# A change to a kernel

A Trainium2 kernel in raw Bass. Each change is traced through the code before it is run; then its result is given, and at the end why.

## The inputs

From the reference program:

~~~python
kernel_name = 'mk_cond_resid_d4_seqx_r2_8cd747'
~~~

The reference program's inputs, by name, type and shape:

~~~text
x: float32 [8, 512, 512]
cond_1024: float32 [8, 512]
mask_Bx1x1xS_ff0: float32 [8, 1, 1, 512]
L0_cond_w_W: float32 [1024, 1024]
L0_cond_w_b: float32 [1024]
L0_cond_wx_W: float32 [512, 512]
L0_cond_wx_b: float32 [512]
L0_cond_wh_W: float32 [512, 512]
L0_cond_wh_b: float32 [512]
L1_cond_Wx: float32 [512, 512]
L1_cond_Wh: float32 [512, 512]
L1_cond_b: float32 [512]
L2_cond_Wx: float32 [512, 512]
L2_cond_Wh: float32 [512, 512]
L2_cond_b: float32 [512]
L3_cond_c_attn_w: float32 [512, 1536]
L3_cond_c_attn_b: float32 [1536]
L3_cond_c_proj_w: float32 [512, 512]
L3_cond_c_proj_b: float32 [512]
L3_cond_uk_w: float32 [512, 512]
L3_cond_uk_b: float32 [512]
L3_cond_uv_w: float32 [512, 512]
L3_cond_uv_b: float32 [512]
~~~

## The kernel

This version passes the check below. Parts that the changes do not touch are left out, as marked.

~~~python
from contextlib import ExitStack
import concourse.bass as bass
from concourse import mybir
F32 = mybir.dt.float32
ALU = mybir.AluOpType
ACT = mybir.ActivationFunctionType
AX = mybir.AxisListType
P = 128
B, T, D = 8, 512, 512
KC = D // P
CH = 16
NCH = T // CH
N = CH * B
G0 = 3 * KC
XW = G0 + KC
SLOTS = 2
LAG12 = [CH + 2, 2 * (CH + 2)]
STEPS = T + LAG12[1]
HR = 2 * CH
XR = 4
# ... lines 21 to 25 left out
BIAS_AT = {}
_at = 0
for _name, _n in BIAS_ROWS:
    BIAS_AT[_name] = _at
    _at += _n
NBIAS = _at
def layers_of(n):
    return [l for l in range(2) if 0 <= n - LAG12[l] < T]
# ... lines 34 to 42 left out
def sum_of(n):
    m, t = divmod(n, CH)
    layer = {0: 0, 2: 1, 4: 2}.get(t)
# ... lines 46 to 51 stand in the diff
        out.append(out[-1] + per_step(n))
    return out
# ... lines 54 to 59 left out
def clear_signals(nc, mem):
    nc.all_engine_barrier(sems_to_clear=mem.sem_range)
def columns_of(rows, j):
    return rows.rearrange("p g (q j r) -> p j g q r", q=KC, j=KC)[:, j]
def scan(nc, mem, sems, a):
    s = sems
    X, h0, h12, xw0, xw12, stage = mem.X, mem.h0, mem.h12, mem.xw0, mem.xw12, mem.stage
    n12 = counts(lambda n: int(bool(layers_of(n))))
    nfill = counts(lambda n: len(fills_of(n)))
    nsum = counts(lambda n: int(sum_of(n) is not None))
    summed = {}
    for n in range(STEPS + 1):
# ... lines 72 to 77 stand in the diff
        return h0[:, n // CH % SLOTS, :, n % CH, :]
    def x_chunk(c):
        return X[:, :, :, c * CH:(c + 1) * CH]
    with nc.Block(no_gpsimd_drain=True) as block:
        @block.sync
        def _(sp):
            def load_tile(i):
                b, tc = tiles[i]
                if i >= XR:
                    sp.wait_ge(s.x_turned, i - XR + 1)
                sp.dma_start(mem.xrows[:, i % XR, :], a["x"][b, tc * P:(tc + 1) * P, :]).then_inc(s.x_in[i % XR], 16)
            def load_layer(l):
                for dst, src in ((mem.wx[l], a[f"L{l}_Wx"]), (mem.wh12[:, l - 1, :, :], a[f"L{l}_Wh"])):
                    sp.dma_start(dst[:, :, :], src.rearrange("(k p) n -> p k n", p=P)).then_inc(s.layer_in[l - 1], 16)
            for i in range(len(tiles)):
                load_tile(i)
                if i == XR - 1:
                    load_layer(1)
                if i == 2 * XR - 1:
# ... lines 97 to 106 stand in the diff
                if n:
                    pe.wait_ge(s.h0_new, n)
                state = h0_at(n - 1) if n else mem.h0_first
                for k in range(KC):
                    for j in range(KC):
                        mm = pe.matmul(mem.ps0[32 * j:32 * j + B, 0:2 * P],
# ... lines 113 to 137 left out
            def fills(n):
                if n >= 2 and nfill[n - 1]:
                    pe.wait_ge(s.fill_kept, nfill[n - 1])
                for f, (layer, c, g) in enumerate(fills_of(n)):
# ... lines 142 to 153 left out
                    mm.then_inc(s.fill_done, 1)
            def turn_tile(i):
                pe.wait_ge(s.x_in[i % XR], 16 * (i // XR + 1))
                if i >= 2:
                    pe.wait_ge(s.x_kept, i - 1)
                for k in range(KC):
# ... lines 160 to 165 stand in the diff
                if layers_of(n):
                    main12(n)
                if fills_of(n):
# ... lines 169 to 174 stand in the diff
                act.wait_ge(s.pre12, n12[n] + 1)
                ls = layers_of(n)
# ... lines 177 to 187 left out
            for n in range(STEPS + 1):
                if n and layers_of(n - 1):
                    tanh12(n - 1)
                if n and tile_of(n - 1) is not None:
# ... lines 192 to 194 left out
                    nc.scalar.copy(X[:, :, b, tc * P:(tc + 1) * P],
                                   mem.xps[i % 2][:, :].rearrange("p (k t) -> p k t", k=KC)).then_inc(s.x_kept, 1)
                if n % CH == 3 and n // CH + 1 < NCH:
                    c = n // CH + 1
                    if c * CH >= P:
                        act.wait_ge(s.x_kept, B * (c * CH // P))
                    act.wait_ge(s.fill_done, nfill[n])
                    nc.scalar.copy(mem.first[:, :, :].rearrange("p k (t b) -> p k t b", b=B),
# ... lines 203 to 208 stand in the diff
                ls = layers_of(n)
# ... lines 210 to 214 left out
                turned = mem.tp12[:, 0:2 * apart].rearrange("p (l x) -> p l x", l=2)[:, :, 0:P].rearrange("p l (q c) -> p l q c", q=KC)
                at = [(n - LAG12[l]) for l in range(2)]
# ... lines 217 to 260 left out
            def step0(n):
# ... lines 262 to 286 left out
                nc.vector.tensor_tensor(mem.held0[:, :, :], mem.gates0[:, KC:2 * KC, :],
                                        state, ALU.mult).then_inc(s.held0, 1)
                dve.wait_ge(s.tanh0, n + 1)
                nc.vector.scalar_tensor_tensor(out=mem.fresh0[:, :, :], in0=mem.gates0[:, KC:2 * KC, :],
                                               scalar=1.0, in1=mem.tanh0[:, :, :],
                                               op0=ALU.subtract, op1=ALU.mult).then_inc(s.fresh0, 1)
                dve.wait_ge(s.fresh0, n + 1)
# ... lines 294 to 299 stand in the diff
                if n and fills_of(n - 1):
# ... lines 301 to 303 left out
                if n and n < T and n % CH == 0:
                    dve.wait_ge(s.fill_kept, nfill[n])
                if n and n % CH == LAG12[0] % CH and n12[n]:
# ... lines 307 to 312 stand in the diff
    loads = []
    for k in range(KC):
        rows = slice(k * P, (k + 1) * P)
# ... lines 316 to 318 left out
    for k in range(KC):
        rows = slice(k * P, (k + 1) * P)
# ... lines 321 to 325 left out
    with nc.Block(no_gpsimd_drain=True) as block:
        @block.sync
        def _(sp):
            for q, (b, tc) in enumerate(tiles):
                if q == XR:
                    sp.dma_start(mem.cond_rows[0:B, :], a["cond"]).then_inc(s.small_in, 16)
                    for name, n in BIAS_ROWS:
                        at = BIAS_AT[name]
                        sp.dma_start(mem.bias_rows[at:at + n, :],
                                     a[names[name]].rearrange("(r c) -> r c", c=P)).then_inc(s.small_in, 16)
                if q >= XR:
                    sp.wait_ge(s.x_turned, q - XR + 1)
                sp.dma_start(mem.xrows[:, q % XR, :],
                             a["x"][b, tc * P:(tc + 1) * P, :]).then_inc(s.x_in[q % XR], 16)
        @block.scalar
        def _(act):
            for i, (dst, src) in enumerate(loads):
                act.dma_start(dst, src).then_inc(s.inputs_in if i < FIRST else s.weights_in, 16)
            for q, (b, tc) in enumerate(tiles):
                if q % 2:
                    act.wait_ge(s.x_turned, q + 1)
                    nc.scalar.copy(mem.X[:, :, b, tc * P:(tc + 1) * P],
                                   mem.xps[q % 2][:, :].rearrange("p (k t) -> p k t", k=KC)).then_inc(s.x_kept1, 1)
            act.wait_ge(s.x_kept, len(tiles) // 2)
            act.wait_ge(s.x_kept1, len(tiles) // 2)
            nc.scalar.copy(mem.first[:, :, :].rearrange("p k (t b) -> p k t b", b=B),
                           mem.X[:, :, :, 0:CH].rearrange("p k b t -> p k t b")).then_inc(s.copied, 1)
            act.wait_ge(s.weights_in, 16 * (len(loads) - FIRST))
        @block.gpsimd
        def _(pool):
            nc.gpsimd.memset(mem.ident[:, :], 0.0).then_inc(s.ident, 1)
            pool.wait_ge(s.ident, 1)
            nc.gpsimd.affine_select(out=mem.ident[:, :], in_=mem.ident[:, :], compare_op=ALU.not_equal,
                                    fill=1.0, base=0, pattern=[[-1, P]],
                                    channel_multiplier=1).then_inc(s.ident, 1)
            nc.gpsimd.memset(mem.xw0[:, :, G0 - KC:G0, :, :], 0.0).then_inc(s.zeroed, 1)
# ... lines 362 to 389 left out
        def _(dve):
# ... lines 391 to 406 left out
            for slot in range(SLOTS):
                for g in range(KC):
                    at = BIAS_AT["wh_b"] + g
                    addend = mem.xw0[:, slot, G0 - KC + g, :, :]
                    nc.vector.tensor_scalar(addend, addend, mem.biasT[:, at:at + 1], None, ALU.add)
            for g in range(G0):
                dve.wait_ge(s.fill_done, g + 1)
                at = g if g < 2 * KC else g + KC
                bias = BIAS_AT["w_b"] + g if g < 2 * KC else BIAS_AT["wx_b"] + g - 2 * KC
# ... lines 416 to 435 stand in the diff
ROWS_OF_LAST = {2: [("rows", 0)], 5: [("rows", 1)], 6: [("rows", 2)], 9: [("rows", 3)]}
OF_NEXT = {11: [("v", 0)], 12: [("k", 0)], 13: [("q", 0)], 14: [("v", 1)], 15: [("v", 2)]}
def jobs_of(i):
    u, l = i // PER, i % PER
    jobs = []
    if u and l in OF_LAST:
        jobs += [(u - 1, *job) for job in OF_LAST[l]]
# ... lines 443 to 548 stand in the diff
    for i in range(UNITS):
# ... lines 550 to 557 left out
        u, hg, qc = unit(i)
# ... lines 559 to 563 left out
    with nc.Block(no_gpsimd_drain=True) as block:
        @block.sync
        def _(sp):
            def load_mask(u):
                if u:
                    sp.wait_ge(s.mask_used, u)
# ... lines 570 to 576 stand in the diff
                    load_mask(u + 2)
                for tc in range(QC):
                    if u + 1 < B:
                        sp.wait_ge(s.product_kept, place[u, "proj", tc] + 1)
                    else:
                        sp.wait_ge(s.out_rows, tc + 1)
                    sp.dma_start(out[u, tc * P:(tc + 1) * P, :].rearrange("t (k c) -> t k c", k=KC),
                                 mem.X[:, :, u, tc * P:(tc + 1) * P]).then_inc(s.out_sent, 16)
            sp.wait_ge(s.out_sent, 16 * QC * B)
        @block.tensor
        def _(pe):
# ... lines 588 to 661 left out
            def weigh(v):
# ... lines 663 to 674 left out
                for kc in range(qc + 1):
                    for g in range(HPG):
                        at = HD * (HPG * hg + g)
                        x = g * (qc + 1) + kc
                        mm = pe.matmul(mem.banks[7][HD * g:HD * (g + 1), cols], mem.v[:, u % 2, kc, at:at + HD],
                                       mem.probsT[v % 2][:, x * P:(x + 1) * P], start=False, stop=(kc == qc),
                                       skip_group_check=True)
                mm.then_inc(s.weighed, 1)
# ... lines 683 to 690 stand in the diff
                    scores(i)
                if 2 <= i < UNITS + 2:
                    turn(i - 2, 0, 2)
                jobs = jobs_of(i) if i < UNITS else []
# ... lines 695 to 769 left out
        def _(dve):
# ... lines 771 to 828 left out
            def sums_of(i):
                u, hg, qc = unit(i)
                slot = i % RING
                dve.wait_ge(s.exps_done, HPG * (i + 1))
                nc.vector.scalar_tensor_tensor(out=mem.sums[:, slot, :], in0=mem.extras[:, slot, 0:EXTRAS * HPG:EXTRAS],
                                               scalar=mem.tail_sum[:, u % 2, qc:qc + 1], in1=mem.sums[:, slot, :],
                                               op0=ALU.mult, op1=ALU.add).then_inc(s.sums_full, 1)
# ... lines 836 to 888 stand in the diff
                    scores_of(i)
                    for job in jobs_of(i):
# ... lines 891 to 893 left out
                if i >= 6 and i % QC == 2:
                    hg = i // QC - 1
                    dve.wait_ge(s.weighed, i - 2)
                    dve.wait_ge(s.turn_kept, ended[i - 2])
                    nc.vector.tensor_tensor(mem.attnT[hg // HG % 2][:, hg % HG, :], mem.banks[7][:, :],
# ... lines 899 to 912 stand in the diff
        @block.gpsimd
        def _(pool):
            def image_in(i):
                u, hg, qc = unit(i)
                pool.wait_ge(s.image_kept, i // QC + 1)
                nc.gpsimd.tensor_copy(mem.probs[qc][:, :, 0], image_scores(i // QC)).then_inc(s.image_in, 1)
            def extras_in(i):
                u, hg, qc = unit(i)
                pool.wait_ge(s.exps_done, HPG * (i + 1))
                nc.gpsimd.tensor_copy(mem.extras[:, i % RING, 1:EXTRAS * HPG:EXTRAS], mem.probs[qc][:, :, 0]).then_inc(s.extras_in, 1)
            for i in range(UNITS + 1):
                if i < UNITS and i % QC == QC - 1:
                    image_in(i)
                if i:
                    extras_in(i - 1)
class Signals:
    def __init__(self, sem):
        self.all = []
        def new(name):
            self.all.append(sem(name))
            return self.all[-1]
        self.small_in = new("small_in")
        self.weights_in = new("weights_in")
# ... lines 936 to 939 left out
        self.zeroed = new("zeroed")
        self.ident = new("ident")
        self.x_turned = new("x_turned")
        self.x_kept = new("x_kept")
        self.x_kept1 = new("x_kept1")
        self.h0_new = new("h0_new")
# ... lines 946 to 962 left out
        self.fill_done = new("fill_done")
# ... lines 964 to 971 stand in the diff
        self.image_zero = new("image_zero")
        self.image_kept = new("image_kept")
# ... lines 974 to 988 stand in the diff
        self.scores_done = new("scores_done")
# ... lines 990 to 996 left out
        self.projected = new("projected")
# ... lines 998 to 1003 stand in the diff
        def sb(stack, name, shape):
            return stack.enter_context(nc.sbuf_tensor(name, shape, F32))
        def bank(name):
            return ctx.enter_context(nc.psum_tensor(name, [P, 512], F32))
# ... lines 1008 to 1014 stand in the diff
        mem.xps = banks[6:8]
        mem.X = sb(ctx, "X", [P, KC, B, T])
        mem.ident = sb(ctx, "ident", [P, P])
        mem.biasT = sb(ctx, "biasT", [P, NBIAS])
        mem.condT = sb(ctx, "condT", [P, KC, B])
        mem.banks = banks
        mem.w_qkv = sb(ctx, "w_qkv", [P, KC, 3 * D])
# ... lines 1022 to 1037 stand in the diff
            mem.gates0 = sb(part, "gates0_sb", [P, 2 * KC, B])
            mem.gated0 = sb(part, "gated0_sb", [P, KC, B])
            mem.mem0 = sb(part, "mem0", [P, KC, B])
            mem.tanh0 = sb(part, "tanh0_sb", [P, KC, B])
# ... lines 1042 to 1049 stand in the diff
                setup(nc, mem, sems, a)
# ... lines 1051 to 1099 stand in the diff
           "wh_W": "L0_cond_wh_W", "wh_b": "L0_cond_wh_b", "L1_Wx": "L1_cond_Wx", "L1_Wh": "L1_cond_Wh",
           "L1_b": "L1_cond_b", "L2_Wx": "L2_cond_Wx", "L2_Wh": "L2_cond_Wh", "L2_b": "L2_cond_b",
# ... lines 1102 to 1120 left out
~~~

## The check

Each version is built for the chip and then run in the instruction-level simulator with its race detector on. The run must end, and the outputs must be finite and agree with the reference within bounds. A version can fail by a data race, a semaphore race, a deadlock, NaN or inf, wrong values, a read of memory that it has not written, or a refusal by the build. The simulator fills memory that was never written with NaN and refuses most reads of bytes that still belong to an earlier tile.

## Change 1, to the kernel above

~~~diff
--- before.py
+++ after.py
@@ -46,6 +46,36 @@
     if layer is not None and 0 <= m - 1 - layer < NCH:
         return layer, m - 1 - layer
     return None
+HG = 4
+HPG = 4
+HD = P // HPG
+QC = T // P
+PER = HG * QC
+UNITS = B * PER
+EXTRAS = 2
+FAR = 32
+MASK_OUT = -10000.0
+FAR_UP = 1.0e30
+HIGHEST = 3.0e38
+TRI = [0, 1 + P, 2 + 3 * P, 3 + 6 * P, 3 + 10 * P]
+RING = 3
+MASK_STEP = T + 20
+EARLY_V = [(0, 0), (0, 1), (0, 2), (1, 1), (1, 2)]
+def tail_plan():
+    v = [("v", u, c, k) for u, c in EARLY_V for k in range(KC)]
+    image = [[("turn", 0, 0), ("turn", 0, 1)], [("turn", 0, 2), ("turn", 0, 3)]]
+    image += [[("k", o)] for o in range(KC)]
+    image += [[("turn", 1, 0), ("turn", 1, 1)], [("turn", 1, 2), ("turn", 1, 3)]]
+    image += [[("image", k)] for k in range(KC)]
+    pieces = [[x] for x in v[:8]] + image + [[x] for x in v[8:]]
+    plan = {}
+    for n in range(T + 1, STEPS):
+        plan[n] = pieces.pop(0) if pieces else []
+        if n >= T + LAG12[0] and len(layers_of(n)) == 1 and pieces and pieces[0][0][0] != "k":
+            plan[n] = plan[n] + (pieces.pop(0) if len(pieces) > STEPS - 1 - n else [])
+    assert not pieces
+    return plan
+TAIL = tail_plan()
 def counts(per_step):
     out = [0]
     for n in range(STEPS + 1):
@@ -72,6 +102,9 @@
         if sum_of(n) is not None:
             summed[sum_of(n)] = nsum[n + 1]
     tiles = TILES[EARLY:]
+    last0, last1 = T - CH, T + 2
+    def tail_of(n, kind):
+        return [x for x in TAIL.get(n, []) if x[0] == kind]
     def tile_of(n):
         return n - TILE_STEP if 0 <= n - TILE_STEP < len(tiles) else None
     def h0_at(n):
@@ -97,10 +130,28 @@
                     load_layer(2)
             sp.wait_ge(s.layer_in[0], 32)
             sp.wait_ge(s.layer_in[1], 32)
+            sp.wait_ge(s.x_turned, len(tiles))
+            for q, src in enumerate((a["qkv_b"][2 * D:3 * D], a["proj_b"])):
+                sp.dma_start(mem.bias_tiles[:, q, :], src.partition_broadcast(P)).then_inc(s.bias_in, 16)
+            def load_weights(dst, src, ready):
+                sp.dma_start(dst[:, :, :], src.rearrange("(k p) n -> p k n", p=P)).then_inc(ready, 16)
+            sp.wait_ge(s.fill_done, nfill[last0])
+            load_weights(mem.w_qkv, a["qkv_w"], s.qkv_in)
             sp.wait_ge(s.update_done, T)
-            for dst, src in ((mem.uk_rows, a["uk_w"]), (mem.uv_rows, a["uv_w"]), (mem.w_proj, a["proj_w"]), (mem.w_qkv, a["qkv_w"])):
-                sp.dma_start(dst[:, :, :], src.rearrange("(k p) n -> p k n", p=P)).then_inc(s.weights_in, 16)
-            sp.wait_ge(s.weights_in, 64)
+            load_weights(mem.image_rows[0], a["uk_w"], s.image_in_rows[0])
+            load_weights(mem.image_rows[1], a["uv_w"], s.image_in_rows[1])
+            sp.wait_ge(s.chunk_sum, summed[0, NCH - 1])
+            sp.dma_start(mem.v_rows[:, :], a["uv_b"].partition_broadcast(B)).then_inc(s.image_bias_in, 16)
+            sp.wait_ge(s.fill_done, nfill[last1])
+            sp.dma_start(mem.mask_all[:, :], a["mask"][0, :].partition_broadcast(P)).then_inc(s.mask_in, 16)
+            sp.dma_start(mem.mask_col[:, :], a["mask"][0, :].rearrange("(k p) -> p k", p=P),
+                         allow_slow_non_contiguous=True).then_inc(s.mask_in, 16)
+            sp.wait_ge(s.image_made, 1)
+            load_weights(mem.w_proj, a["proj_w"], s.proj_in)
+            for ready in (s.qkv_in, *s.image_in_rows, s.image_bias_in, s.proj_in):
+                sp.wait_ge(ready, 16)
+            sp.wait_ge(s.bias_in, 32)
+            sp.wait_ge(s.mask_in, 32)
         @block.tensor
         def _(pe):
             def main0(n):
@@ -160,6 +211,50 @@
                     mm = pe.transpose(mem.xps[i % 2][:, k * P:(k + 1) * P],
                                       mem.xrows[:, i % XR, k * P:(k + 1) * P], mem.ident[:, :])
                 mm.then_inc(s.x_turned, 1)
+            def early_v(u, c, k):
+                q = EARLY_V.index((u, c))
+                if k == 0:
+                    pe.wait_ge(s.qkv_in, 16)
+                    pe.wait_ge(s.h0_new, T)
+                    pe.wait_ge(s.chunk_sum, summed[2, (c + 1) * P // CH - 1])
+                    if q >= 2:
+                        pe.wait_ge(s.v_kept, q - 1)
+                mm = pe.matmul(mem.vps[q % 2][:, :], X[:, k, u, c * P:(c + 1) * P], mem.w_qkv[:, k, 2 * D:3 * D],
+                               start=(k == 0), stop=(k == KC - 1))
+                if k == KC - 1:
+                    mm.then_inc(s.v_made, 1)
+            def turn_image(w, k):
+                q = KC * w + k
+                pe.wait_ge(s.image_in_rows[w], 16)
+                pe.wait_ge(s.x_kept, len(tiles))
+                if q >= 2:
+                    pe.wait_ge(s.turn_kept, q - 1)
+                for o in range(KC):
+                    mm = pe.transpose(mem.xps[q % 2][:, o * P:(o + 1) * P],
+                                      mem.image_rows[w][:, o, k * P:(k + 1) * P], mem.ident[:, :])
+                mm.then_inc(s.turned, 1)
+            def image_k(o):
+                pe.wait_ge(s.turn_kept, KC)
+                for k in range(KC):
+                    mm = pe.matmul(mem.kps[:, B * o:B * (o + 1)], mem.image_T[:, k, o * P:(o + 1) * P],
+                                   mem.condT[:, k, :], start=(k == 0), stop=(k == KC - 1))
+                mm.then_inc(s.image_k_made, 1)
+            def image_v(k):
+                pe.wait_ge(s.turn_kept, 2 * KC)
+                mm = pe.matmul(mem.xps[0][0:B, :], mem.condT[:, k, :], mem.image_T[:, k, :],
+                               start=(k == 0), stop=(k == KC - 1))
+                if k == KC - 1:
+                    mm.then_inc(s.image_made, 1)
+            def tail(n):
+                for kind, *what in TAIL.get(n, []):
+                    if kind == "v":
+                        early_v(*what)
+                    elif kind == "turn":
+                        turn_image(*what)
+                    elif kind == "k":
+                        image_k(*what)
+                    else:
+                        image_v(*what)
             for n in range(STEPS):
                 if n < T:
                     main0(n)
@@ -169,6 +264,7 @@
                     fills(n)
                 if tile_of(n) is not None:
                     turn_tile(tile_of(n))
+                tail(n)
         @block.scalar
         def _(act):
             def tanh12(n):
@@ -203,6 +299,12 @@
                                    x_chunk(c).rearrange("p k b t -> p k t b")).then_inc(s.copied, 1)
                 if n < T:
                     gates(n)
+                for _, w, k in tail_of(n - 1, "turn"):
+                    q = KC * w + k
+                    act.wait_ge(s.turned, q + 1)
+                    if w:
+                        act.wait_ge(s.image_k_made, KC)
+                    nc.scalar.copy(mem.image_T[:, k, :], mem.xps[q % 2][:, :]).then_inc(s.turn_kept, 1)
         @block.vector
         def _(dve):
             def pre12(n):
@@ -294,6 +396,16 @@
                 dve.wait_ge(s.held0, n + 1)
                 nc.vector.tensor_tensor(h0_at(n), mem.held0[:, :, :], mem.fresh0[:, :, :],
                                         ALU.subtract).then_inc(s.h0_new, 1)
+            def keep_image_k(o):
+                col = BIAS_AT["uk_b"] + o
+                nc.vector.tensor_scalar(mem.k_column[:, o, :], mem.kps[:, B * o:B * (o + 1)],
+                                        mem.biasT[:, col:col + 1], None, ALU.add)
+                for g in range(HPG):
+                    rows = slice(HD * g, HD * (g + 1))
+                    nc.vector.tensor_scalar(mem.k_image[rows, :, o, g], mem.kps[rows, B * o:B * (o + 1)],
+                                            mem.biasT[rows, col:col + 1], None, ALU.add)
+            at = BIAS_AT["qkv_b"]
+            nc.vector.tensor_scalar(mem.q_bias[:, :], mem.biasT[:, at:at + HG], -HD ** -0.5, None, ALU.mult)
             for n in range(STEPS + 1):
                 if n and layers_of(n - 1):
                     pre12(n - 1)
@@ -307,6 +419,70 @@
                     dve.wait_ge(s.fill_kept, nfill[n])
                 if n < T:
                     step0(n)
+                for _, u, c, k in tail_of(n - 1, "v"):
+                    if k == KC - 1:
+                        q = EARLY_V.index((u, c))
+                        dve.wait_ge(s.v_made, q + 1)
+                        dve.wait_ge(s.bias_in, 32)
+                        nc.vector.tensor_tensor(mem.v[:, u, c, :], mem.vps[q % 2][:, :], mem.bias_tiles[:, 0, :],
+                                                ALU.add).then_inc(s.v_kept, 1)
+                for _, o in tail_of(n - 1, "k"):
+                    dve.wait_ge(s.image_k_made, o + 1)
+                    dve.wait_ge(s.image_zero, 1)
+                    keep_image_k(o)
+                for _, k in tail_of(n - 1, "image"):
+                    if k == KC - 1:
+                        dve.wait_ge(s.image_made, 1)
+                        dve.wait_ge(s.image_bias_in, 16)
+                        nc.vector.tensor_tensor(mem.v_rows[0:B, :], mem.xps[0][0:B, :], mem.v_rows[0:B, :], ALU.add)
+                if n == MASK_STEP:
+                    dve.wait_ge(s.fill_done, nfill[last1])
+                    nc.vector.memset(mem.tail_sum[:, :, :], 0.0)
+                    nc.vector.memset(mem.neg_later[:, :, QC - 1:QC], HIGHEST)
+                    for qc in range(QC - 1):
+                        nc.vector.memset(mem.addends[:, TRI[qc]:TRI[qc] + 1], 0.0)
+                    masked(nc, mem, s, dve, 0)
+                    dve.wait_ge(s.drop_made, 1)
+                if MASK_STEP < n <= MASK_STEP + QC:
+                    ins = addends(nc, mem, n - MASK_STEP - 1)
+                    if n == MASK_STEP + QC:
+                        ins.then_inc(s.mask_used, 1)
+                if n == MASK_STEP + QC + 1:
+                    hidden_extreme(nc, mem, s, dve, 0)
+        @block.gpsimd
+        def _(pool):
+            nc.gpsimd.memset(mem.k_image[:, :, :, :], 0.0).then_inc(s.image_zero, 1)
+            nc.gpsimd.memset(mem.drop[:, :], -HIGHEST).then_inc(s.zeroed, 1)
+            pool.wait_ge(s.zeroed, 1)
+            nc.gpsimd.affine_select(out=mem.drop[:, :], in_=mem.drop[:, :], compare_op=ALU.is_ge, fill=FAR_UP, base=0,
+                                    pattern=[[-1, P]], channel_multiplier=1).then_inc(s.drop_made, 1)
+            pool.wait_ge(s.x_turned, len(tiles))
+            nc.gpsimd.memset(mem.pick[:, :, :], 0.0).then_inc(s.zeroed, 1)
+            pool.wait_ge(s.zeroed, 2)
+            for q in range(QC):
+                ins = nc.gpsimd.memset(mem.pick[:, :, FAR * q + 1:FAR * q + EXTRAS * HPG:EXTRAS], 1.0)
+            ins.then_inc(s.picked, 1)
+            pool.wait_ge(s.picked, 1)
+            nc.gpsimd.affine_select(out=mem.pick[:, :, :], in_=mem.pick[:, :, :], compare_op=ALU.is_ge, fill=0.0, base=0,
+                                    pattern=[[-1, B], [0, P]], channel_multiplier=1).then_inc(s.picked, 1)
+            pool.wait_ge(s.picked, 2)
+            nc.gpsimd.affine_select(out=mem.pick[:, :, :], in_=mem.pick[:, :, :], compare_op=ALU.is_ge, fill=0.0, base=0,
+                                    pattern=[[1, B], [0, P]], channel_multiplier=-1).then_inc(s.picked, 1)
+            pool.wait_ge(s.fill_done, nfill[last0])
+            nc.gpsimd.memset(mem.probs_extra[:, :, :], 0.0)
+            pool.wait_ge(s.chunk_sum, summed[0, NCH - 1])
+            nc.gpsimd.memset(mem.hidden_w[:, :, :], 0.0)
+            nc.gpsimd.memset(mem.head_block[:, :], 1.0).then_inc(s.zeroed, 1)
+            pool.wait_ge(s.zeroed, 3)
+            for sign in (1, -1):
+                for q in range(QC):
+                    rows = mem.head_block[FAR * q:FAR * (q + 1), :].rearrange("p (g c) -> p g c", g=HPG)
+                    ins = nc.gpsimd.affine_select(out=rows, in_=rows, compare_op=ALU.is_ge, fill=0.0,
+                                                  base=1 if sign > 0 else 0, pattern=[[2 * sign, HPG], [0, HD]],
+                                                  channel_multiplier=-sign)
+                ins.then_inc(s.head_made, 1)
+                if sign > 0:
+                    pool.wait_ge(s.head_made, 1)
 def setup(nc, mem, sems, a):
     s = sems
     tiles = TILES[:EARLY]
@@ -416,20 +592,7 @@
                 nc.vector.tensor_scalar(mem.xw0[:, 0, at, :, :],
                                         mem.fillps[g % 2][:, 0:N].rearrange("p (t b) -> p t b", b=B),
                                         mem.biasT[:, bias:bias + 1], None, ALU.add).then_inc(s.fill_kept, 1)
-HG = 4
-HPG = 4
-HD = P // HPG
-QC = T // P
-PER = HG * QC
-UNITS = B * PER
-EXTRAS = 2
-FAR = 32
-MASK_OUT = -10000.0
-FAR_UP = 1.0e30
-HIGHEST = 3.0e38
-TRI = [0, 1 + P, 2 + 3 * P, 3 + 6 * P, 3 + 10 * P]
-RING = 4
-HEAD_START = [("k", 0), ("q", 0), ("v", 0), ("v", 1), ("v", 2)]
+HEAD_START = [("k", 0), ("q", 0)]
 OWN = {0: [("k", 1), ("v", 3)], 1: [("q", 1)], 2: [("hidden", 0)], 4: [("k", 2)], 5: [("q", 2)],
        8: [("k", 3)], 9: [("q", 3)]}
 OF_LAST = {3: [("proj", 0)], 6: [("proj", 1)], 7: [("proj", 2)], 10: [("proj", 3)]}
@@ -443,106 +606,41 @@
     if l in OWN:
         jobs += [(u, *job) for job in OWN[l]]
     if u + 1 < B and l in OF_NEXT:
-        jobs += [(u + 1, *job) for job in OF_NEXT[l]]
+        jobs += [(u + 1, *job) for job in OF_NEXT[l] if job[0] != "v" or (u + 1, job[1]) not in EARLY_V]
     if u and l in ROWS_OF_LAST:
         jobs += [(u - 1, *job) for job in ROWS_OF_LAST[l]]
     return jobs
 def unit(i):
     return i // PER, i % PER // QC, i % QC
-def attention_setup(nc, mem, sems, a):
-    s = sems
-    ukT, uvT = mem.ukT, mem.uvT
-    turns = [(rows, dst, o, k) for rows, dst in ((mem.uk_rows, ukT), (mem.uv_rows, uvT)) for k in range(KC) for o in range(KC)]
-    NTURN = len(turns) // KC
-    with nc.Block(no_gpsimd_drain=True) as block:
-        @block.sync
-        def _(sp):
-            for q, src in enumerate((a["qkv_b"][2 * D:3 * D], a["proj_b"], a["uv_b"])):
-                sp.dma_start(mem.row_biases[0:1, q, :], src.rearrange("(o n) -> o n", o=1)).then_inc(s.small_in, 16)
-        @block.gpsimd
-        def _(pool):
-            nc.gpsimd.memset(mem.ones[0:1, :], 1.0).then_inc(s.ident, 1)
-            nc.gpsimd.memset(mem.drop[:, :], -HIGHEST).then_inc(s.zeroed, 1)
-            nc.gpsimd.memset(mem.pick[:, :, :], 0.0).then_inc(s.zeroed, 1)
-            pool.wait_ge(s.zeroed, 2)
-            nc.gpsimd.affine_select(out=mem.drop[:, :], in_=mem.drop[:, :],
-                                    compare_op=ALU.is_ge, fill=FAR_UP, base=0,
-                                    pattern=[[-1, P]], channel_multiplier=1).then_inc(s.zeroed, 1)
-            for q in range(QC):
-                ins = nc.gpsimd.memset(mem.pick[:, :, FAR * q + 1:FAR * q + EXTRAS * HPG:EXTRAS], 1.0)
-            ins.then_inc(s.picked, 1)
-            pool.wait_ge(s.picked, 1)
-            nc.gpsimd.affine_select(out=mem.pick[:, :, :], in_=mem.pick[:, :, :],
-                                    compare_op=ALU.is_ge, fill=0.0, base=0,
-                                    pattern=[[-1, B], [0, P]], channel_multiplier=1).then_inc(s.picked, 1)
-            pool.wait_ge(s.picked, 2)
-            nc.gpsimd.affine_select(out=mem.pick[:, :, :], in_=mem.pick[:, :, :],
-                                    compare_op=ALU.is_ge, fill=0.0, base=0,
-                                    pattern=[[1, B], [0, P]], channel_multiplier=-1)
-            nc.gpsimd.memset(mem.hidden_w[:, :, :], 0.0)
-            nc.gpsimd.memset(mem.probs_extra[:, :, :], 0.0)
-            nc.gpsimd.memset(mem.head_wide[:, :], 0.0).then_inc(s.head_wide, 1)
-            nc.gpsimd.memset(mem.k_image[:, :, :, :], 0.0).then_inc(s.image_zero, 1)
-        @block.tensor
-        def _(pe):
-            pe.wait_ge(s.ident, 1)
-            pe.wait_ge(s.small_in, 48)
-            for q in range(2):
-                mm = pe.matmul(mem.banks[q][:, :], mem.ones[0:1, :], mem.row_biases[0:1, q, :],
-                               start=True, stop=True)
-            mm.then_inc(s.rows_made, 1)
-            pe.wait_ge(s.head_wide, 2)
-            pe.transpose(mem.banks[6][:, 0:P], mem.head_wide[:, :], mem.ident[:, :]).then_inc(s.head_turned, 1)
-            for q in range(NTURN):
-                if q >= 2:
-                    pe.wait_ge(s.turn_kept, q - 1)
-                for r in range(KC):
-                    rows, dst, o, k = turns[q * KC + r]
-                    mm = pe.transpose(mem.banks[2 + q % 2][:, o * P:(o + 1) * P],
-                                      rows[:, o, k * P:(k + 1) * P], mem.ident[:, :])
-                mm.then_inc(s.turned, 1)
-            pe.wait_ge(s.turn_kept, NTURN)
-            for o in range(KC):
-                for k in range(KC):
-                    pe.matmul(mem.banks[4][:, B * o:B * (o + 1)],
-                              ukT[:, k, o * P:(o + 1) * P], mem.condT[:, k, :],
-                              start=(k == 0), stop=(k == KC - 1))
-            pe.matmul(mem.banks[5][0:B, :], mem.ones[0:1, 0:B], mem.row_biases[0:1, 2, :], start=True, stop=False)
-            for k in range(KC):
-                mm = pe.matmul(mem.banks[5][0:B, :], mem.condT[:, k, :], uvT[:, k, :],
-                               start=False, stop=(k == KC - 1))
-            mm.then_inc(s.image_made, 1)
-        @block.vector
-        def _(dve):
-            dve.wait_ge(s.head_wide, 1)
-            for g in range(HPG):
-                mine = mem.head_wide[HD * g:HD * (g + 1), :].rearrange("p (q c) -> p q c", q=QC)
-                ins = nc.vector.memset(mine[:, :, EXTRAS * g:EXTRAS * (g + 1)], 1.0)
-            ins.then_inc(s.head_wide, 1)
-            nc.vector.memset(mem.tail_sum[:, :, :], 0.0)
-            nc.vector.memset(mem.neg_later[:, :, QC - 1:QC], HIGHEST)
-            dve.wait_ge(s.head_turned, 1)
-            nc.vector.tensor_copy(mem.head_block[:, :], mem.banks[6][:, 0:P])
-            dve.wait_ge(s.rows_made, 1)
-            for q in range(2):
-                nc.vector.tensor_copy(mem.bias_tiles[:, q, :], mem.banks[q][:, :])
-            for q in range(NTURN):
-                dve.wait_ge(s.turned, q + 1)
-                _, dst, _, k = turns[q * KC]
-                nc.vector.tensor_copy(dst[:, k, :], mem.banks[2 + q % 2][:, :]).then_inc(s.turn_kept, 1)
-            dve.wait_ge(s.image_made, 1)
-            dve.wait_ge(s.image_zero, 1)
-            for hg in range(HG):
-                col = BIAS_AT["uk_b"] + hg
-                nc.vector.tensor_scalar(mem.k_column[:, hg, :], mem.banks[4][:, B * hg:B * (hg + 1)],
-                                        mem.biasT[:, col:col + 1], None, ALU.add)
-                for g in range(HPG):
-                    rows = slice(HD * g, HD * (g + 1))
-                    nc.vector.tensor_scalar(mem.k_image[rows, :, hg, g], mem.banks[4][rows, B * hg:B * (hg + 1)],
-                                            mem.biasT[rows, col:col + 1], None, ALU.add)
-            nc.vector.tensor_copy(mem.v_rows[0:B, :], mem.banks[5][0:B, :])
-            at = BIAS_AT["qkv_b"]
-            nc.vector.tensor_scalar(mem.q_bias[:, :], mem.biasT[:, at:at + HG], -HD ** -0.5, None, ALU.mult)
+def masked(nc, mem, s, dve, u):
+    dve.wait_ge(s.mask_in, 32 * (u + 1))
+    if u:
+        dve.wait_ge(s.hidden_exp, u)
+    nc.vector.tensor_scalar(mem.neg_far[:, :], mem.mask_all[:, :], -1.0, -MASK_OUT,
+                            ALU.mult, ALU.add).then_inc(s.mask_made, 1)
+    nc.vector.tensor_scalar(mem.far_col[:, :], mem.mask_col[:, :], -1.0, -MASK_OUT, ALU.mult, ALU.add)
+    dve.wait_ge(s.mask_made, 2 * u + 1)
+    for qc in range(QC - 1):
+        ins = nc.vector.tensor_reduce(mem.neg_later[:, u % 2, qc:qc + 1], mem.neg_far[:, (qc + 1) * P:T], AX.X, ALU.min)
+    ins.then_inc(s.mask_made, 1)
+    dve.wait_ge(s.mask_made, 2 * u + 2)
+    nc.vector.tensor_scalar(mem.later_max[:, u % 2, :], mem.neg_later[:, u % 2, :], -1.0, None,
+                            ALU.mult).then_inc(s.masked_ready, 1)
+def addends(nc, mem, qc):
+    at, n = TRI[qc] + int(qc < QC - 1), P * qc
+    if qc:
+        nc.vector.tensor_scalar(mem.addends[:, at:at + n], mem.mask_all[:, 0:n], -1.0, None, ALU.mult)
+    nc.vector.scalar_tensor_tensor(out=mem.addends[:, at + n:at + n + P], in0=mem.mask_all[:, n:n + P], scalar=-1.0,
+                                   in1=mem.drop[:, :], op0=ALU.mult, op1=ALU.max)
+    return nc.vector.scalar_tensor_tensor(out=mem.replacing[:, qc, :], in0=mem.drop[:, :], scalar=-1.0,
+                                          in1=mem.neg_far[:, n:n + P], op0=ALU.mult, op1=ALU.max)
+def hidden_extreme(nc, mem, s, dve, u):
+    dve.wait_ge(s.mask_used, u + 1)
+    nc.vector.tensor_reduce(mem.neg_inside[:, :], mem.replacing[:, :, :], AX.X, ALU.min).then_inc(s.extreme, 1)
+    dve.wait_ge(s.extreme, 2 * u + 1)
+    nc.vector.tensor_tensor(mem.neg_hidden[:, u % 2, :], mem.neg_inside[:, :], mem.neg_later[:, u % 2, :],
+                            ALU.min).then_inc(s.extreme, 1)
+    dve.wait_ge(s.extreme, 2 * u + 2)
 def attention(nc, mem, sems, a, out):
     s = sems
     order = [(0, *job) for job in HEAD_START]
@@ -570,7 +668,6 @@
                 sp.dma_start(mem.mask_all[:, :], a["mask"][u, :].partition_broadcast(P)).then_inc(s.mask_in, 16)
                 sp.dma_start(mem.mask_col[:, :], a["mask"][u, :].rearrange("(k p) -> p k", p=P),
                              allow_slow_non_contiguous=True).then_inc(s.mask_in, 16)
-            load_mask(0)
             load_mask(1)
             for u in range(B):
                 if u + 2 < B:
@@ -683,8 +780,6 @@
             product(0, "k", 0)
             product(0, "q", 0)
             image_products(mem.banks[4], 0, 0).then_inc(s.image_made, 1)
-            for job in HEAD_START[2:]:
-                product(0, *job)
             pe.wait_ge(s.image_kept, 1)
             for i in range(UNITS + 3):
                 if i < UNITS:
@@ -836,53 +931,15 @@
                 dve.wait_ge(s.sums_full, i + 1)
                 nc.vector.reciprocal(mem.shares[:, slot, :].rearrange("p (g c) -> p g c", g=HPG),
                                      mem.sums[:, slot, :].unsqueeze(2).to_broadcast([P, HPG, HD])).then_inc(s.sums_ready, 1)
-            def masked(u):
-                dve.wait_ge(s.mask_in, 32 * (u + 1))
-                if u:
-                    dve.wait_ge(s.hidden_exp, u)
-                nc.vector.tensor_scalar(mem.neg_far[:, :], mem.mask_all[:, :], -1.0, -MASK_OUT,
-                                        ALU.mult, ALU.add).then_inc(s.mask_made, 1)
-                nc.vector.tensor_scalar(mem.far_col[:, :], mem.mask_col[:, :], -1.0, -MASK_OUT, ALU.mult, ALU.add)
-                dve.wait_ge(s.mask_made, 2 * u + 1)
-                for qc in range(QC - 1):
-                    ins = nc.vector.tensor_reduce(mem.neg_later[:, u % 2, qc:qc + 1], mem.neg_far[:, (qc + 1) * P:T], AX.X, ALU.min)
-                ins.then_inc(s.mask_made, 1)
-                dve.wait_ge(s.mask_made, 2 * u + 2)
-                nc.vector.tensor_scalar(mem.later_max[:, u % 2, :], mem.neg_later[:, u % 2, :], -1.0, None,
-                                        ALU.mult).then_inc(s.masked_ready, 1)
             def hidden_weights(u):
                 dve.wait_ge(s.hidden_exp, u + 1)
                 for qc in range(QC - 1):
                     dst = mem.hidden_w[:, qc:QC - 1, FAR * qc:FAR * qc + EXTRAS * HPG:EXTRAS]
                     ins = nc.vector.tensor_copy(dst, mem.hidden_col[:, qc, qc + 1:QC].unsqueeze(2).to_broadcast([P, QC - 1 - qc, HPG]))
                 ins.then_inc(s.hidden_ready, 1)
-            def hidden_extreme(u):
-                dve.wait_ge(s.mask_used, u + 1)
-                nc.vector.tensor_reduce(mem.neg_inside[:, :], mem.replacing[:, :, :], AX.X, ALU.min).then_inc(s.extreme, 1)
-                dve.wait_ge(s.extreme, 2 * u + 1)
-                nc.vector.tensor_tensor(mem.neg_hidden[:, u % 2, :], mem.neg_inside[:, :], mem.neg_later[:, u % 2, :],
-                                        ALU.min).then_inc(s.extreme, 1)
-                dve.wait_ge(s.extreme, 2 * u + 2)
-            def addends(qc):
-                at, n = TRI[qc] + int(qc < QC - 1), P * qc
-                if qc:
-                    nc.vector.tensor_scalar(mem.addends[:, at:at + n], mem.mask_all[:, 0:n], -1.0, None, ALU.mult)
-                nc.vector.scalar_tensor_tensor(out=mem.addends[:, at + n:at + n + P], in0=mem.mask_all[:, n:n + P], scalar=-1.0,
-                                               in1=mem.drop[:, :], op0=ALU.mult, op1=ALU.max)
-                return nc.vector.scalar_tensor_tensor(out=mem.replacing[:, qc, :], in0=mem.drop[:, :], scalar=-1.0,
-                                                      in1=mem.neg_far[:, n:n + P], op0=ALU.mult, op1=ALU.max)
-            masked(0)
-            for qc in range(QC - 1):
-                nc.vector.memset(mem.addends[:, TRI[qc]:TRI[qc] + 1], 0.0)
-            for qc in range(QC):
-                ins = addends(qc)
-            ins.then_inc(s.mask_used, 1)
             keep(0, "k", 0)
             keep(0, "q", 0)
             hidden_weights(0)
-            for job in HEAD_START[2:]:
-                keep(0, *job)
-            hidden_extreme(0)
             for i in range(UNITS + 3):
                 u, l = i // PER, i % PER
                 if i < UNITS:
@@ -899,14 +956,14 @@
                                             mem.shareT[:, hg % 2, :], ALU.mult).then_inc(s.weighed_kept, 1)
                 if u + 1 < B:
                     if l == 8:
-                        masked(u + 1)
+                        masked(nc, mem, s, dve, u + 1)
                     if l == 10:
                         hidden_weights(u + 1)
                     if l >= 12:
-                        ins = addends(l - 12)
+                        ins = addends(nc, mem, l - 12)
                         if l == 15:
                             ins.then_inc(s.mask_used, 1)
-                            hidden_extreme(u + 1)
+                            hidden_extreme(nc, mem, s, dve, u + 1)
             for tc in range(QC):
                 dve.wait_ge(s.projected, tc + 1)
                 keep_rows(B - 1, tc, mem.banks[tc]).then_inc(s.out_rows, 1)
@@ -964,8 +1021,17 @@
         self.fill_kept = new("fill_kept")
         self.chunk_sum = new("chunk_sum")
         self.copied = new("copied")
+        self.bias_in = new("bias_in")
+        self.qkv_in = new("qkv_in")
+        self.image_in_rows = [new(f"image_rows{w}_in") for w in range(2)]
+        self.image_bias_in = new("image_bias_in")
+        self.proj_in = new("proj_in")
+        self.v_made = new("v_made")
+        self.v_kept = new("v_kept")
+        self.image_k_made = new("image_k_made")
+        self.drop_made = new("drop_made")
+        self.head_made = new("head_made")
         self.layer_in = [new(f"layer{l}_in") for l in (1, 2)]
-        self.rows_made = new("rows_made")
         self.turned = new("turned")
         self.turn_kept = new("turn_kept")
         self.image_made = new("image_made")
@@ -974,15 +1040,6 @@
         self.image_in = new("image_in")
         self.extras_in = new("extras_in")
         self.picked = new("picked")
-        self.head_wide = new("head_wide")
-        self.head_turned = new("head_turned")
-        self.mask_in = new("mask_in")
-        self.mask_made = new("mask_made")
-        self.mask_used = new("mask_used")
-        self.masked_ready = new("masked_ready")
-        self.extreme = new("extreme")
-        self.tail_summed = new("tail_summed")
-        self.hidden_exp = new("hidden_exp")
         self.hidden_ready = new("hidden_ready")
         self.product_done = new("product_done")
         self.product_kept = new("product_kept")
@@ -998,6 +1055,14 @@
         self.out_rows = new("out_rows")
         self.out_sent = new("out_sent")
         self.x_in = [new(f"x_in{q}") for q in range(4)]
+        self.once = len(self.all)
+        self.mask_in = new("mask_in")
+        self.mask_made = new("mask_made")
+        self.mask_used = new("mask_used")
+        self.masked_ready = new("masked_ready")
+        self.extreme = new("extreme")
+        self.tail_summed = new("tail_summed")
+        self.hidden_exp = new("hidden_exp")
 def build(nc, a, out):
     mem = Mem()
     with ExitStack() as ctx:
@@ -1008,7 +1073,7 @@
         sems = Signals(lambda name: ctx.enter_context(nc.semaphore(name)))
         nums = [x.num for x in sems.all]
         assert nums == list(range(nums[0], nums[0] + len(nums)))
-        mem.sem_range = range(nums[0], nums[-1] + 1)
+        mem.sem_range = range(nums[0], nums[sems.once])
         banks = [bank(f"bank{q}") for q in range(8)]
         mem.ps0, mem.ps12, mem.ps0o = banks[0:3]
         mem.fillps = banks[4:6]
@@ -1022,16 +1087,51 @@
         mem.wh0 = sb(ctx, "wh0", [P, KC, G0 // KC, D])
         parts = mem.wh0[:, :, :, :].rearrange("p k g c -> p (k g c)").rearrange("p (s k n) -> p s k n", s=3, k=KC)
         mem.w_proj, *mem.attnT = (parts[:, q, :, :] for q in range(3))
-        mem.uk_rows, mem.uv_rows = mem.attnT
+        mem.image_T, mem.image_rows = mem.w_proj, mem.attnT
+        mem.v = sb(ctx, "v", [P, 2, QC, D])
+        mem.xw0 = mem.v[:, :, :, :].rearrange("p u k d -> p (u k d)").rearrange("p (s g t b) -> p s g t b", s=SLOTS, g=XW, t=CH)
+        rows = sb(ctx, "rows", [P, XR, D])
+        mem.xrows = rows
+        mem.bias_tiles = rows[:, 0:2, :]
+        mem.pick = rows[0:B, 2:4, :].rearrange("p a d -> p (a d)").rearrange("p (b c) -> p b c", b=B)
+        mem.probs_extra = sb(ctx, "probs_extra", [P, QC, P])
+        mem.first = mem.probs_extra
+        states = sb(ctx, "states", [P, SLOTS * KC * CH * B])
+        mem.h0 = states[:, :].rearrange("p (s k t b) -> p s k t b", s=SLOTS, k=KC, t=CH)
+        mem.v_rows = states[0:B, 0:D]
+        mem.hidden_w = states[:, D:D + (QC - 1) * P].rearrange("p (k c) -> p k c", k=QC - 1)
+        mem.head_block = states[:, D + (QC - 1) * P:D + QC * P]
+        sums = sb(ctx, "sums0", [P, 2 * KC * N])
+        stage0 = sums[:, :].rearrange("p (s k n) -> p s k n", s=2, k=KC)
+        mem.neg_far = sums[:, 0:T]
+        mem.replacing = sums[:, T:2 * T].rearrange("p (k c) -> p k c", k=QC)
+        wx1 = sb(ctx, "wx1", [P, KC * D])
+        mem.addends = wx1[:, 0:TRI[-1]]
+        mem.mask_all = wx1[:, TRI[-1]:TRI[-1] + T]
+        at = TRI[-1] + T
+        mem.mask_col, mem.far_col, mem.neg_inside = (wx1[:, at + QC * q:at + QC * (q + 1)] for q in range(3))
+        at += 3 * QC
+        mem.neg_later, mem.later_max, mem.neg_hidden, mem.tail_sum = (
+            wx1[:, at + 2 * QC * q:at + 2 * QC * (q + 1)].rearrange("p (u k) -> p u k", u=2) for q in range(4))
+        at += 8 * QC
+        mem.hidden_col = wx1[:, at:at + (QC - 1) * QC].rearrange("p (q k) -> p q k", q=QC - 1)
+        at += (QC - 1) * QC
+        mem.image_scores = wx1[:, at:at + 2 * HPG].rearrange("p (x g) -> p x g", x=2)
+        at += 2 * HPG
+        mem.sums = wx1[:, at:at + RING * HPG].rearrange("p (x g) -> p x g", x=RING)
+        mem.drop = sb(ctx, "drop", [P, P])
+        mem.k_image = sb(ctx, "k_image", [P, B, HG, HPG])
+        mem.k_column = sb(ctx, "k_column", [P, HG, B])
+        mem.q_bias = sb(ctx, "q_bias", [P, HG])
+        mem.vps = [banks[3], banks[0]]
+        mem.kps = banks[2]
         with ExitStack() as part:
-            mem.h0 = sb(part, "h0", [P, SLOTS, KC, CH, B])
             mem.h0_first = mem.condT[:, :, :]
             mem.h12 = sb(part, "h12", [P, KC, HR, 2, B])
-            mem.wx = [mem.w_qkv, sb(part, "wx1", [P, KC, D]), sb(part, "wx2", [P, KC, D])]
+            mem.wx = [mem.w_qkv, wx1[:, :].rearrange("p (k d) -> p k d", k=KC), sb(part, "wx2", [P, KC, D])]
             mem.wh12 = sb(part, "wh12", [P, 2, KC, D])
-            mem.xw0 = sb(part, "xw0", [P, SLOTS, XW, CH, B])
             mem.xw12 = sb(part, "xw12", [P, 2, 2, KC, CH, B])
-            mem.stage = [sb(part, f"stage{l}", [P, 2, KC, N]) for l in (1, 2)]
+            mem.stage = [stage0, sb(part, "stage2", [P, 2, KC, N])]
             mem.tp0 = sb(part, "tp0", [P, G0 // KC * P])
             mem.tp12 = sb(part, "tp12", [P, 2 * (P + B)])
             mem.pre0 = sb(part, "pre0_sb", [P, G0, B])
@@ -1042,8 +1142,6 @@
             mem.held0 = sb(part, "held0", [P, KC, B])
             mem.fresh0 = sb(part, "fresh0_sb", [P, KC, B])
             mem.sum12 = sb(part, "sum12", [P, 2, KC, B])
-            mem.first = sb(part, "first", [P, KC, N])
-            mem.xrows = sb(part, "xrows", [P, XR, D])
             with ExitStack() as load:
                 mem.bias_rows = sb(load, "bias_rows", [P, P])
                 mem.cond_rows = sb(load, "cond_rows", [P, D])
@@ -1051,49 +1149,16 @@
                 clear_signals(nc, mem)
             scan(nc, mem, sems, a)
             clear_signals(nc, mem)
-        mem.bias_tiles = sb(ctx, "bias_tiles", [P, 2, D])
-        mem.drop = sb(ctx, "drop", [P, P])
-        mem.k_image = sb(ctx, "k_image", [P, B, HG, HPG])
-        mem.k_column = sb(ctx, "k_column", [P, HG, B])
-        mem.v_rows = sb(ctx, "v_rows", [B, D])
-        mem.pick = sb(ctx, "pick", [B, B, P])
-        mem.q_bias = sb(ctx, "q_bias", [P, HG])
-        mem.head_block = sb(ctx, "head_block", [P, P])
-        mem.tail_sum = sb(ctx, "tail_sum", [P, 2, QC])
-        mem.probs_extra = sb(ctx, "probs_extra", [P, QC, P])
-        mem.neg_later = sb(ctx, "neg_later", [P, 2, QC])
-        mem.hidden_w = sb(ctx, "hidden_w", [P, QC - 1, P])
-        with ExitStack() as load:
-            mem.ukT = sb(load, "ukT", [P, KC, D])
-            mem.uvT = sb(load, "uvT", [P, KC, D])
-            mem.row_biases = sb(load, "row_biases", [P, 3, D])
-            mem.head_wide = sb(load, "head_wide", [P, P])
-            mem.ones = sb(load, "ones", [1, P])
-            attention_setup(nc, mem, sems, a)
-            clear_signals(nc, mem)
         mem.qT = sb(ctx, "qT", [P, 2, T])
         mem.kT = sb(ctx, "kT", [P, 2, 1 + T])
-        mem.v = sb(ctx, "v", [P, 2, QC, D])
         mem.probs = [sb(ctx, f"probs{qc}", [P, HPG, 1 + P * (qc + 1)]) for qc in range(QC)]
         mem.probsT = [sb(ctx, f"probsT{q}", [P, HPG * P * (3 + q)]) for q in range(2)]
         mem.extras = sb(ctx, "extras", [P, RING, HPG * EXTRAS])
         mem.shares = sb(ctx, "shares", [P, RING, P])
         mem.shareT = sb(ctx, "shareT", [P, 2, T])
-        mem.mask_all = sb(ctx, "mask_all", [P, T])
-        mem.mask_col = sb(ctx, "mask_col", [P, QC])
-        mem.neg_far = sb(ctx, "neg_far", [P, T])
-        mem.far_col = sb(ctx, "far_col", [P, QC])
-        mem.hidden_col = sb(ctx, "hidden_col", [P, QC - 1, QC])
-        mem.later_max = sb(ctx, "later_max", [P, 2, QC])
-        mem.neg_inside = sb(ctx, "neg_inside", [P, QC])
-        mem.neg_hidden = sb(ctx, "neg_hidden", [P, 2, QC])
-        mem.addends = sb(ctx, "addends", [P, TRI[-1]])
-        mem.replacing = sb(ctx, "replacing", [P, QC, P])
-        mem.image_scores = sb(ctx, "image_scores", [P, 2, HPG])
         mem.v_extra = sb(ctx, "v_extra", [P, 2, D])
         mem.minima = sb(ctx, "minima", [P, RING, HPG])
         mem.neg_max = sb(ctx, "neg_max", [P, RING, HPG])
-        mem.sums = sb(ctx, "sums", [P, RING, HPG])
         attention(nc, mem, sems, a, out)
 _INPUTS = {"x": "x", "cond": "cond_1024", "mask": "mask_Bx1x1xS_ff0",
            "w_W": "L0_cond_w_W", "w_b": "L0_cond_w_b", "wx_W": "L0_cond_wx_W", "wx_b": "L0_cond_wx_b",
~~~

### Trace

1. Hunks in order.
   - Constants move up; RING goes 4 to 3; `tail_plan` and `last0, last1 = 496, 514` are added.
   - Scan sync: bias, qkv, image, mask and proj loads on their own semaphores.
   - Scan PE: `early_v` (banks 3 and 0), `turn_image` (banks 6 and 7), `image_k` (bank 2), `image_v` (bank 6).
   - Scan ACT: copies into `image_T`. Scan DVE: `v`, `k_column`, `k_image`, `v_rows`, mask work. Scan Pool: `drop`, `pick`, `probs_extra`, `hidden_w`, `head_block`.
   - `attention_setup` is removed; mask helpers become global; HEAD_START loses v.
   - Signals: seven moved behind `once` and left out of `sem_range`. Memory: many aliases.

2. Plan. STEPS = 548, so n runs 513..547, 35 steps. Pieces: 8 + 12 + 12 = 32. At n = 530 the second pop needs 14 > 17, which is false, and it stays false. So v is at 513..520, turns at 521 and 522, k at 523..526, turns at 527 and 528, image at 529..532, v at 533..544. `assert not pieces` holds.

3. Weights. Is `w_qkv` overwritten while it serves as `wx[0]`? `sp.wait_ge(s.fill_done, nfill[last0])` covers fills through step 495. The last `first` copy is at n = 483 (c = 31). The lines of `fills_of` are left out, but the last layer 0 chunk is needed from step 496. `image_rows` alias `wh0` parts 1 and 2, loaded after `update_done` T as before. `image_T` (part 0) is written only after `turned`, hence later.

4. `mem.v` over `xw0`: 2*4*512 = 4096 and 2*16*16*8 = 4096. `early_v` waits `h0_new` T, and DVE writes v after `v_made`. The last xw0 use feeds h0(511), so the alias is ordered. X needs chunk 23 of layer 2 at c = 2: m = 26, n = 420, and `summed[2, 23]` is waited.

5. `image_T` reuse. ACT for w = 1 waits `image_k_made` 4, so k products finish before the overwrite. PE q = 4 waits `turn_kept` 3, and `image_v` waits 8. `w_proj` is loaded after `image_made` 1, the last read. Each waited event precedes its waiter in step order; no cycle appears.

6. Accumulation groups. `early_v` spans four steps in bank 3 or 0, and `image_v` four steps in bank 6. Does another start clear their bits? `main12` works in its own bank by name, `main0` has ended, and x tiles are finished (`x_kept`). The four `image_k` groups in bank 2 run one after another in disjoint columns; starting the next clears bits but leaves data.

7. Bank 2 readers. DVE reads `mem.kps[:, 0:8]` after `image_k_made` 1, in iteration 524. PE writes columns 8:16 in step 524, after `main12(524)`. That waits at most for state 523, which ACT makes from the sum that DVE writes earlier in iteration 524, and no printed wait holds `image_k(1)` for `keep_image_k(0)`. The bytes are disjoint but the bank and quadrants are the same. The Trainium skill's PSUM page says simultaneous access there is a collision even at disjoint columns. PE has all of `main12(524)` in front while DVE has five small operations, so overlap in time is unlikely, though not excluded. This stays open.

8. Rows buffer. Bias tiles (slots 0, 1) and `pick` (slots 2, 3) both follow `x_turned` at `len(tiles)`, when every tile has been loaded and read. `pick` is 2*512 = 8*128.

9. States. `v_rows`, `hidden_w` and `head_block` follow `summed[0, 31]`, the sum at step 512. Columns 512 + 384 + 128 = 1024 are exact. The in-place add waits `image_made` and `image_bias_in`.

10. Is `head_block` the same matrix? Sign 1 keeps p <= 2g+1; sign -1 keeps p >= 2g. Row 32q+2g or +1 carries ones on head g, as the removed transpose gave. Between passes Pool waits `head_made` 1. The second increment has no waiter before the clear; `nc.all_engine_barrier(...)` stands between, and its inner drain is not printed. DVE likewise leaves `v_kept` 4 and 5 unwaited.

11. Mask area of wx1: 1283+512+12+32+12+8+12 = 1871 <= 2048. Loads and the first DVE writes wait `fill_done` nfill[514]. Layer 1 chunk 31 is first needed at step 514. `neg_far` and `replacing` over stage 0 are written at 532 or later, after the layer 1 sum at 530. `drop` is waited through `drop_made`.

12. Counts across the clear. `range(nums[0], nums[sems.once])` excludes `mask_in` onward. Scan leaves mask_in 32, mask_made 2, mask_used 1, extreme 2. For u = 1 the waits are 64, 3, 4, 2, 3 and 4: consistent. `load_mask(0)` is gone, and `load_mask(1)` waits mask_used 1, already met.

13. v jobs. Early are (0,0..2) and (1,1), (1,2). OWN[0] still makes v 3, and (1,0) comes at l = 11. `jobs_of` drops exactly the early ones.

14. Space in words per partition. Persistent: 16384+128+32+6144+6144+4096+2048+512+1024+1024+2048+128+128+32+4 = 39876, plus NBIAS. Scan with load: 12944, giving 52820. Attention: 1024+1026+5136+3584+24+384+1024+1024+24 = 13250, giving 53126. The limit, about 208 KiB, is about 53,200 words, so NBIAS may reach about 75 before padding. The visible names (w_b 8, wx_b 4, wh_b 4, L1 and L2 4 each, uk_b 4, qkv_b about 12) make about 40: 212664 of about 212,800 bytes. Small rounding fits; padding rules are unseen.

15. RING = 3. Pool writes `extras` slot i%3 after exps_done of i, which needs `scores_of(i)` on DVE. By then Pool must know each reader of unit i-3 complete, not merely issued. The calls of `sums_of` and the share transposes are left out, so this cannot be settled.

16. Weighing. No printed line gives a certain fault: aliases are closed by waits such as those on `fill_done`, `chunk_sum`, `x_turned`, `h0_new`, `update_done` and `image_made`. The riskiest access is the bank 2 read of step 7, disjoint in bytes and closed by no line; if counted by bank it is a data race and would be met first. Next come the roughly 140 spare bytes and the three-slot ring. The forecast is a narrow pass.

Verdict before the run: it passes the check (chance of passing: 60 in 100).

### Result

The version failed with a data race.

~~~text
PsumBankConflict: PSUM bank conflict (core 0): PE WRITE(bank2) and the earlier DVE READ(bank2) both use PSUM bank 2, partitions 0-31, and nothing orders them: the earlier instruction is DVE instruction #6892 and engine PE is only synchronized with DVE instructions through #6890.
Prior Instruction I-55988 : DVE TensorScalarPtr out=[dt.float32@k_image_set:[[128, 32], [16, 8]]] in=[dt.float32@bank2_set:[[512, 32], [1, 8]], dt.float32@biasT_set+40:[[48, 32], [1, 1]]] op0=AluOpType.add reverse0=False op1=AluOpType.bypass reverse1=False apply_transpose=False is_tensor_scalar_addr=False is_scalar_tensor_tensor=False is_tensor_tensor_scan=False negate_second_output=False 
Current Instruction I-37447 :  PE Matmult wait:S[turn_kept]>=4 out=[dt.float32@bank2_set+8:[[512, 128], [1, 8]]] in=[dt.float32@condT_set:[[32, 128], [1, 8]], dt.float32@wh0_set+128:[[6144, 128], [1, 128]]] start_tensor_calc=True stop_tensor_calc=False tile_size=(128, 128) tile_position=(0, 0) 
~~~

## Trying a fix

Step 7 found this: DVE #6892 is `keep_image_k(0)` reading bank2, partitions 0-31; the PE Matmult into `bank2_set+8` is the first of `image_k(1)`, synchronized only through #6890. Every later `image_k` must wait until the previous columns are kept, through a signal of its own.

~~~diff
--- before.py
+++ after.py
@@ -236,4 +236,6 @@
             def image_k(o):
                 pe.wait_ge(s.turn_kept, KC)
+                if o:
+                    pe.wait_ge(s.image_k_kept, o)
                 for k in range(KC):
                     mm = pe.matmul(mem.kps[:, B * o:B * (o + 1)], mem.image_T[:, k, o * P:(o + 1) * P],
@@ -403,6 +405,7 @@
                 for g in range(HPG):
                     rows = slice(HD * g, HD * (g + 1))
-                    nc.vector.tensor_scalar(mem.k_image[rows, :, o, g], mem.kps[rows, B * o:B * (o + 1)],
-                                            mem.biasT[rows, col:col + 1], None, ALU.add)
+                    ins = nc.vector.tensor_scalar(mem.k_image[rows, :, o, g], mem.kps[rows, B * o:B * (o + 1)],
+                                                  mem.biasT[rows, col:col + 1], None, ALU.add)
+                ins.then_inc(s.image_k_kept, 1)
             at = BIAS_AT["qkv_b"]
             nc.vector.tensor_scalar(mem.q_bias[:, :], mem.biasT[:, at:at + HG], -HD ** -0.5, None, ALU.mult)
@@ -1030,4 +1033,5 @@
         self.v_kept = new("v_kept")
         self.image_k_made = new("image_k_made")
+        self.image_k_kept = new("image_k_kept")
         self.drop_made = new("drop_made")
         self.head_made = new("head_made")
~~~

The last bank 2 read of `keep_image_k(o - 1)` now precedes `image_k(o)`. No cycle shows: `keep_image_k(0)` stands in DVE iteration 524 and needs PE step 523; `image_k(1)` ends PE step 524. The semaphore lies before `once`, is cleared with the others and takes no SBUF. The three-slot ring and the cleared, partly unwaited counts may still hide a second fault; these weigh less than the cured one. Chance of passing: 77 in 100.

The patched version passed the check.

The pass confirms that `image_k_kept` closes the bank 2 conflict and that the check meets no deadlock and no second fault. The waits inside `main12` and `pre12`, on which the argument against a cycle also rests, are left out of the print; the patched version was not run on a chip. The patch cures the fault and keeps the change. It gives up the overlap of `image_k(o)` with `keep_image_k(o - 1)`. Moving all four keeps behind `image_k_made` KC, at `o == KC - 1`, would likewise order them without that signal.

## Why change 1 failed

Two engines must be ordered by PSUM bank and quadrant, not by address, as the Trainium skill's PSUM page says. Before the change, `image_made` came after all four groups, and DVE waited for it before its first read. A chip does not hold either access back: if the two overlap, that page gives `PSUM_COLLISION` and mostly wrong data for the reader. Whether they would overlap in this schedule was not measured.

The trace in hindsight. Step 7 found the missing order, then weighed run time: "overlap in time is unlikely". The check asks for an order, and the amount of PE work in front of the write is not one. Step 16 repeated that the access is "closed by no line", yet ranked it as a mere risk and forecast a pass. That `main12` waits at most for state 523 rests on left-out lines. The message bears it out, and an access that no printed line orders should have led to a forecast of failure.

Step 14 estimated NBIAS as about 40. The `biasT` row in the message is 48 words, so by that step's sums the attention total is 212696 bytes, with about 100 to spare before padding; the build accepted it.

Step 15 left RING = 3 open. The patched version keeps it and passes the simulator.

To carry over. When several small products share a bank and a quadrant of PSUM and another engine drains one before the next is written, look for a wait, or a chain of waits, from the drain back to the next write. Any two accesses by different engines to one bank and quadrant need such an order, two reads included. Disjoint columns and a long instruction stream in front do not replace it.
